# A change to a kernel

A Trainium2 kernel in Tile for eight cores. Each change is traced through the code before it is run; then its result is given, and at the end why.

## The inputs

From the reference program:

~~~python
kernel_name = 'mk_seq_preln_d2_jaxref_r8_4f5690'
~~~

The reference program's inputs, by name, type and shape, before any split over the cores:

~~~text
L0_attn_x: bfloat16 [4, 512, 256]
L0_attn_Wq: bfloat16 [256, 256]
L0_attn_bq: bfloat16 [256]
L0_attn_Wk: bfloat16 [256, 256]
L0_attn_bk: bfloat16 [256]
L0_attn_Wv: bfloat16 [256, 256]
L0_attn_bv: bfloat16 [256]
L0_attn_Wo: bfloat16 [256, 256]
L0_attn_bo: bfloat16 [256]
L0_ffn_router_w: bfloat16 [256, 64]
L0_ffn_router_bias: bfloat16 [64]
L0_ffn_wg: bfloat16 [64, 256, 64]
L0_ffn_wu: bfloat16 [64, 256, 64]
L0_ffn_wd: bfloat16 [64, 64, 256]
L0_ffn_swg: bfloat16 [2, 256, 256]
L0_ffn_swu: bfloat16 [2, 256, 256]
L0_ffn_swd: bfloat16 [2, 256, 256]
L1_attn_gamma: bfloat16 [256]
L1_attn_beta: bfloat16 [256]
L1_attn_W1: bfloat16 [128, 256]
L1_attn_b1: bfloat16 [128]
L1_attn_W2: bfloat16 [64, 128]
L1_attn_b2: bfloat16 [64]
L1_attn_W3: bfloat16 [1, 64]
L1_attn_b3: bfloat16 [1]
L1_attn_Wqkv: bfloat16 [192, 256]
L1_attn_bqkv: bfloat16 [192]
L1_attn_Wout: bfloat16 [256, 64]
L1_attn_bout: bfloat16 [256]
L1_ffn_weight: bfloat16 [256, 256]
L1_ffn_scale_weight: bfloat16 [256]
L1_ffn_bias: bfloat16 [256]
~~~

## The kernel

This version passes the check below. Parts that the changes do not touch are left out, as marked.

~~~python
import contextlib
import concourse.bass as bass
from concourse import mybir
BF = mybir.dt.bfloat16
F16 = mybir.dt.float16
F32 = mybir.dt.float32
I32 = mybir.dt.int32
ACT = mybir.ActivationFunctionType
OP = mybir.AluOpType
AX = mybir.AxisListType
GROUP = [list(range(8))]
NEG = -1.0e30
def input_shard_spec():
    return {"L0_attn_x": (("core_a", "core_b"), None, None)}
def kernel(tc, ins, outs):
# ... lines 16 to 19 left out
    partner = (pid // 2) * 2 + (1 - par)
    def mm(o, pairs, **kw):
        n = len(pairs)
        for i, (l, r) in enumerate(pairs):
            nc.tensor.matmul(o, l, r, start=(i == 0), stop=(i == n - 1), **kw)
    with tc.sbuf_pool(name="c", bufs=1) as C, tc.sbuf_pool(name="w", bufs=2) as W:
        mes = contextlib.ExitStack()
        M = mes.enter_context(tc.sbuf_pool(name="m", bufs=1))
        xin = ins["L0_attn_x"]
        x_sb = C.tile([128, 4, 256], BF, name="x_sb")
        wa = {n: M.tile([128, 2, 256], BF, name=f"wa_{n}") for n in "qkvo"}
        def ld(eng, o, i):
            eng.dma_start(out=o, in_=i)
        def row(n):
            return ins[n][:].rearrange("(o f) -> o f", o=1)
        def col(n):
            return ins[n][:].rearrange("(p o) -> p o", o=1)
        ld(nc.sync, x_sb[:, 0:2, :], xin[0, bass.ds(par * 256, 256), :].rearrange("(t p) f -> p t f", p=128))
        ld(nc.scalar, x_sb[:, 2:4, :], xin[0, bass.ds(256 - par * 256, 256), :].rearrange("(t p) f -> p t f", p=128))
        for n, e in zip("qkvo", (nc.sync, nc.scalar, nc.sync, nc.scalar)):
            ld(e, wa[n][:], ins[f"L0_attn_W{n}"][:, :].rearrange("(p k) f -> p k f", k=2))
        bqk = C.tile([128, 2, 2], BF, name="bqk")
        ld(nc.scalar, bqk[:, 0, :], ins["L0_attn_bq"][:].rearrange("(m p) -> p m", p=128))
        ld(nc.scalar, bqk[:, 1, :], ins["L0_attn_bk"][:].rearrange("(m p) -> p m", p=128))
        rows = C.tile([1, 4, 256], BF, name="rows")
        bvc = C.tile([128, 2], BF, name="bvc")
        ld(nc.sync, bvc[:], ins["L0_attn_bv"][:].rearrange("(p k) -> p k", k=2))
        ld(nc.sync, rows[:, 1, :], row("L0_attn_bo"))
        rw = C.tile([128, 2, 64], BF, name="rw")
        ld(nc.sync, rw[:], ins["L0_ffn_router_w"][:, :].rearrange("(p k) f -> p k f", k=2))
# ... lines 50 to 54 left out
        ld(nc.sync, SG[:].rearrange("p s k f -> p s (k f)"), ins["L0_ffn_swg"][:].rearrange("s (p k) f -> p s (k f)", k=2))
        ld(nc.sync, SU[:].rearrange("p s k f -> p s (k f)"), ins["L0_ffn_swu"][:].rearrange("s (p k) f -> p s (k f)", k=2))
        ld(nc.sync, SD[:], ins["L0_ffn_swd"][:].rearrange("s (m p) d -> p (s m) d", p=128))
# ... lines 58 to 60 left out
        w1n = C.tile([128, 256], BF, name="w1n")
        ld(nc.sync, w1n[:], ins["L1_attn_W1"][:, :])
        w2n = C.tile([64, 128], BF, name="w2n")
        ld(nc.sync, w2n[:], ins["L1_attn_W2"][:, :])
        wqn = C.tile([96, 2, 256], BF, name="wqn")
        ld(nc.sync, wqn[:], ins["L1_attn_Wqkv"][:, :].rearrange("(m p) f -> p m f", p=96))
        won = C.tile([128, 2, 64], BF, name="won")
        ld(nc.sync, won[:], ins["L1_attn_Wout"][:, :].rearrange("(m p) f -> p m f", p=128))
        wfn = C.tile([128, 2, 256], BF, name="wfn")
        ld(nc.sync, wfn[:], ins["L1_ffn_weight"][:, :].rearrange("(m p) f -> p m f", p=128))
        swt = C.tile([128, 2], BF, name="swt")
        ld(nc.sync, swt[:], ins["L1_ffn_scale_weight"][:].rearrange("(m p) -> p m", p=128))
# ... lines 73 to 75 left out
        ld(nc.sync, gb[:, 0, :], ins["L1_attn_gamma"][:].rearrange("(p k) -> p k", k=2))
        ld(nc.sync, gb[:, 1, :], ins["L1_attn_beta"][:].rearrange("(p k) -> p k", k=2))
# ... lines 78 to 81 left out
        for g in range(2):
            ld(nc.sync, b2[64 * g:64 * g + 64, :], col("L1_attn_b2"))
            ld(nc.sync, w3c[64 * g:64 * g + 64, :], ins["L1_attn_W3"][:, :].rearrange("o p -> p o"))
        b3 = C.tile([128, 1], BF, name="b3")
        ld(nc.sync, b3[:], row("L1_attn_b3").to_broadcast([128, 1]))
# ... lines 87 to 89 left out
        for c in range(4):
            e = slice(16 * c, 16 * c + 16)
            for wt, n in ((G, "L0_ffn_wg"), (U, "L0_ffn_wu")):
                stg = M.tile([128, 16, 2, 64], BF, name="stg", bufs=6)
                ld(nc.sync, stg[:].rearrange("p e k f -> p e (k f)"), ins[n][e].rearrange("e (p k) f -> p e (k f)", k=2))
                big.append((wt, e, stg))
            ld(nc.sync, D[:, 8 * c:8 * c + 8, :], ins["L0_ffn_wd"][e].rearrange("(a b) f d -> (b f) a d", b=2))
        kip = tc.keep_in_program_order
        def relayout(a, b):
            for wt, e, stg in big[a:b]:
                kip(nc.gpsimd.tensor_copy(wt[:, :, e, :], stg[:].rearrange("p e k f -> p k e f")))
        id32 = C.tile([128, 128], F32, name="id32")
        nc.gpsimd.memset(id32[:], 1.0)
        nc.gpsimd.affine_select(out=id32[:], in_=id32[:], pattern=[[-1, 128]], compare_op=OP.is_equal, fill=0.0, base=0, channel_multiplier=1)
        half = C.tile([128, 32], F32, name="half")
        nc.gpsimd.memset(half[:], 0.5)
        onec = C.tile([128, 1], F16, name="onec")
        nc.vector.memset(onec[:], 1.0)
        one32 = C.tile([128, 128], F32, name="one32")
        nc.vector.memset(one32[:], 1.0)
        phalf = C.tile([128, 4], F32, name="phalf")
        nc.gpsimd.memset(phalf[:], -0.5)
        id16 = C.tile([128, 128], F16, name="id16")
        nc.vector.tensor_copy(id16[:], id32[:])
        id2 = C.tile([128, 64], F16, name="id2")
        nc.vector.tensor_tensor(id2[:], id16[:, 0:64], id16[:, 64:128], op=OP.add)
        sel = M.tile([128, 64, 64], F16, name="sel")
        def sel_build(a, b):
            nc.scalar.copy(sel[:, a:b, :], id2[:, a:b, None].to_broadcast([128, b - a, 64]))
        sel_build(0, 32)
        idb = C.tile([128, 128], BF, name="idb")
        nc.vector.tensor_copy(idb[:], id32[:])
        idn = C.tile([128, 128], BF, name="idn")
# ... lines 123 to 128 stand in the diff
            st = W.tile([128, n, 6], F32, name=f"st_{name}")
            mv = W.tile([128, n, 2], F32, name=f"mv_{name}")
            rs = W.tile([128, n], F32, name=f"rs_{name}")
            for t in range(n):
                nc.vector.bn_stats(out=st[:, t, :], in_=src(t))
                nc.vector.bn_aggr(out=mv[:, t, :], in_=st[:, t, :])
            nc.gpsimd.tensor_scalar(rs[:], mv[:, :, 1], 1e-5, None, op0=OP.add)
            nc.gpsimd.tensor_tensor(rs[:], rs[:], phalf[:, :n], op=OP.pow)
            return mv, rs
        def ln_apply(o, src, mv, rs, t):
            nc.vector.tensor_scalar(o, src, mv[:, t, 0:1], rs[:, t:t + 1], op0=OP.subtract, op1=OP.mult)
        x1 = C.tile([128, 2, 256], F32, name="x1")
        xThi = C.tile([128, 2, 256], F16, name="xThi")
        xTlo = C.tile([128, 2, 256], BF, name="xTlo")
        combT = C.tile([128, 256], F16, name="combT")
        k4 = C.tile([128, 8, 512], F16, name="k4")
        q4 = C.tile([128, 8, 256], F16, name="q4")
        v4 = C.tile([128, 4, 32, 32], F16, name="v4")
        with tc.psum_pool(name="pa", bufs=2) as PA, tc.sbuf_pool(name="a", bufs=1) as A:
            wz = A.tile([128, 512], BF, name="wz")
            nc.vector.memset(wz[:], 0.0)
            pwz = PA.tile([128, 512], F32, name="pwz", tag="s", bufs=4)
            for _ in range(11):
# ... lines 152 to 156 left out
            for hf in range(2):
                mv, rs = ln_stats(lambda t: x_sb[:, 2 * hf + t, :], 2, "a")
                for t2 in range(2):
                    t = 2 * hf + t2
                    ln_apply(xn[:, t, :], x_sb[:, t, :], mv, rs, t2)
                    for k in range(2):
                        nc.tensor.transpose(pT[:, k, 128 * t:128 * t + 128], xn[:, t, k::2], id32[:])
                o = slice(256 * hf, 256 * hf + 256)
                nc.scalar.copy(aThi[:, :, o], pT[:, :, o])
# ... lines 166 to 177 left out
            def proj(m):
                pq = PA.tile([128, 512], F32, name="pq", tag="s", bufs=4)
                mm(pq[:, :256], [(wa["q"][:, k, 128 * m:128 * m + 128], a[:, k, 0:256]) for k in range(2) for a in (aThi, aTlo)])
                nc.vector.tensor_scalar(qT[:, m, :], pq[:, :256], bqk[:, 0, m:m + 1], 0.5, op0=OP.add, op1=OP.mult)
                pk = PA.tile([128, 512], F32, name="pk", tag="s", bufs=4)
                mm(pk[:], [(wa["k"][:, k, 128 * m:128 * m + 128], a[:, k, :]) for k in range(2) for a in (aThi, aTlo)])
                nc.scalar.activation(kT[:, m, :], pk[:], ACT.Identity, bias=bqk[:, 1, m:m + 1])
            def scores(t, m):
# ... lines 186 to 188 left out
                nc.vector.tensor_reduce(nmax[:, t, 2 * m:2 * m + 2], ps[:], axis=AX.X, op=OP.max, negate=True)
# ... lines 190 to 192 left out
            def vproj(t):
                pv = PA.tile([128, 512], F32, name="pv", tag="s", bufs=4)
                mm(pv[:, :256], [(a[:, k, 128 * t:128 * t + 128], wa["v"][:, k, :]) for k in range(2) for a in (aThi, aTlo)])
                nc.scalar.copy(vhi[:, t, :], pv[:, :256])
                nc.vector.tensor_tensor(vlo[:, t, :], pv[:, :256], vhi[:, t, :], op=OP.subtract)
            def ptrans(t, m):
                pt = PA.tile([128, 2, 4, 128], F16, name="pt", tag="s", bufs=4)
# ... lines 200 to 203 left out
            def avo(t):
                nc.vector.reciprocal(rinv[:, t, :], rsum[:, t, :])
                pf = PA.tile([128, 4, 64], F32, name="pf", tag="s", bufs=4)
                for h in range(4):
                    mm(pf[:, h, :], [(PT[t][:, h, j, :], v[:, j, 64 * h:64 * h + 64]) for j in range(4) for v in (vhi, vlo)])
                nc.vector.tensor_tensor(f32t[:, t, :].rearrange("p (h d) -> p h d", h=4), pf[:], rinv[:, t, :, None].to_broadcast([128, 4, 64]), op=OP.mult)
                pfT = PA.tile([128, 2, 128], F32, name="pfT", tag="s", bufs=4)
                for k in range(2):
                    nc.tensor.transpose(pfT[:, k, :], f32t[:, t, k::2], id32[:])
                fhi = W.tile([128, 2, 128], F16, name="fhi")
                flo = W.tile([128, 2, 128], BF, name="flo")
                nc.scalar.copy(fhi[:], pfT[:])
                nc.vector.tensor_tensor(flo[:], pfT[:], fhi[:], op=OP.subtract)
                po = PA.tile([128, 512], F32, name="po", tag="s", bufs=4)
                mm(po[:, :256], [(a[:, k, :], wa["o"][:, k, :]) for k in range(2) for a in (fhi, flo)])
                nc.vector.tensor_tensor(x1[:, t, :], po[:, :256], xb[:, t, :], op=OP.add)
            bvb = A.tile([128, 2, 128], BF, name="bvb")
            nc.vector.tensor_copy(bvb[:], bvc[:, :, None].to_broadcast([128, 2, 128]))
            pbo = PA.tile([128, 512], F32, name="pbo", tag="s", bufs=4)
# ... lines 223 to 225 left out
            mm(pbo[:, :256], [(bvb[:, k, :], wa["o"][:, k, :]) for k in range(2)] + [(ones[:, :128], rows[:, 1, :])])
            nc.vector.tensor_tensor(xb[:], x_sb[:, 0:2, :], pbo[:, None, 0:256].to_broadcast([128, 2, 256]), op=OP.add)
# ... lines 228 to 242 left out
            pT2 = PA.tile([128, 2, 256], F32, name="pT2", tag="s", bufs=4)
            prb = PA.tile([128, 512], F32, name="prb", tag="s", bufs=4)
            nc.tensor.matmul(prb[:, :64], ones[:, :128], rb_row[:], start=True, stop=True)
            rbb = A.tile([128, 64], F32, name="rbb")
            nc.vector.tensor_copy(rbb[:], prb[:, :64])
            for t in range(2):
                mv, rs = ln_stats(lambda _: x1[:, t, :], 1, "b")
                ln_apply(xn2[:, t, :], x1[:, t, :], mv, rs, 0)
                for k in range(2):
                    nc.tensor.transpose(pT2[:, k, 128 * t:128 * t + 128], xn2[:, t, k::2], id32[:])
                o = slice(128 * t, 128 * t + 128)
                nc.scalar.copy(xThi[:, :, o], pT2[:, :, o])
                nc.vector.tensor_tensor(xTlo[:, :, o], pT2[:, :, o], xThi[:, :, o], op=OP.subtract)
            relayout(3, 8)
            kip(nc.gpsimd.memset(k4[:], 1.0))
            kip(nc.gpsimd.memset(q4[:], 0.0))
            kip(nc.gpsimd.memset(v4[:], 0.0))
            kip(nc.gpsimd.memset(v4[:].rearrange("p j (r s) x -> p (j r) (s x)", r=4)[:, :, 2:2 + 35 * 7 + 1:35], 1.0))
            lgt = C.tile([128, 2, 64], F32, name="lgt")
            lb = C.tile([128, 2, 64], F32, name="lb")
            for t in range(2):
                pl = PA.tile([128, 512], F32, name="pl", tag="s", bufs=4)
                mm(pl[:, :64], [(a[:, k, 128 * t:128 * t + 128], rw[:, k, :]) for k in range(2) for a in (xThi, xTlo)])
                nm = W.tile([128, 1], F32, name="nm")
                nc.vector.tensor_reduce(nm[:], pl[:, :64], axis=AX.X, op=OP.max, negate=True)
                nc.scalar.activation(lgt[:, t, :], pl[:, :64], ACT.Exp, bias=nm[:])
                nc.vector.tensor_tensor(lb[:, t, :], pl[:, :64], rbb[:], op=OP.add)
            sel_build(32, 64)
        def top4(t):
# ... lines 272 to 274 left out
            nc.vector.scalar_tensor_tensor(cm[:], lb[:, t, :], m8[:, 3:4], lgt[:, t, :], op0=OP.is_ge, op1=OP.mult)
            cs = W.tile([128, 1], F32, name="cs")
            nc.vector.reduce_sum(cs[:], cm[:], axis=AX.X)
            nc.vector.reciprocal(cs[:], cs[:])
            nc.vector.tensor_scalar(cm[:], cm[:], cs[:], None, op0=OP.mult)
# ... lines 280 to 283 left out
        w1T = C.tile([128, 2, 128], F32, name="w1T")
# ... lines 285 to 288 left out
        bqe = C.tile([1, 192], F16, name="bqe")
        w2T = C.tile([128, 64], BF, name="w2T")
        wqkT = C.tile([128, 2, 128], F16, name="wqkT")
        wtT = C.tile([128, 2, 192], F16, name="wtT")
# ... lines 293 to 297 left out
        x2 = C.tile([128, 2, 256], F32, name="x2")
        with tc.psum_pool(name="pm", bufs=2, reuse_waits="tile") as PM, tc.psum_pool(name="pmo", bufs=1, reuse_waits="tile") as PMO, tc.sbuf_pool(name="ms", bufs=4, reuse_waits="tile") as MS:
# ... lines 300 to 302 left out
            def gu(un):
                pg = PM.tile([128, 2, 256], F32, name="pg")
                pu = PM.tile([128, 2, 256], F32, name="pu")
                for pd, S_, E_ in ((pg, SG, G), (pu, SU, U)):
                    for i in range(2):
# ... lines 308 to 312 left out
                        mm(pd[:, i, :], [(ws[k], xThi[:, k, :]) for k in range(2)])
                sg = MS.tile([128, 2, 256], F32, name="sg")
                anchor["act"] = nc.scalar.activation(sg[:], pg[:], ACT.Silu).ins
                return pu, sg
            def mul(un, pu, sg):
                if un < 2:
                    hh = MS.tile([128, 2, 256], F16, name="hh")
                    nc.vector.tensor_tensor(hh[:], pu[:], sg[:], op=OP.mult)
                    hhs[un] = hh
                else:
                    su = MS.tile([128, 2, 256], F32, name="su")
                    anchor["dve"] = nc.vector.tensor_tensor(su[:], pu[:], sg[:], op=OP.mult).ins
                    sus[un] = su
            def selm(un):
# ... lines 327 to 331 left out
                nc.vector.tensor_tensor(hh[:], pcb[:], sus[un][:], op=OP.mult)
                hhs[un] = hh
            def down(un):
                for i in range(2):
                    dw = SD[:, 2 * un + i, :] if un < 2 else D[:, 2 * (un - 2) + i, :]
                    for t in range(2):
                        anchor["pe"] = nc.tensor.matmul(acc[t][:, :256], hhs[un][:, i, 128 * t:128 * t + 128], dw, start=(un == 0 and i == 0), stop=(un == n_units - 1 and i == 1)).ins
            gb32 = C.tile([128, 2], F32, name="gb32")
            def prep():
# ... lines 341 to 345 left out
                for k in range(2):
                    nc.tensor.transpose(tp[:, 128 * k:128 * k + 128], w1n[:, k::2], idb[:])
# ... lines 348 to 353 left out
                for k in range(2):
                    nc.vector.tensor_scalar(w1T[:, k, :], tp[:, 128 * k:128 * k + 128], gb32[:, k:k + 1], None, op0=OP.mult)
                nc.scalar.copy(w2T[:], tp[:, 256:320])
                nc.scalar.copy(woT[:], tp[0:64, 768:1024])
                wraw = MS.tile([128, 2, 192], BF, name="wraw", bufs=1)
                for k in range(2):
                    nc.scalar.copy(wraw[:, k, :], tp[:, 384 + 192 * k:384 + 192 * k + 192])
                    nc.scalar.activation(wtT[:, k, :], wraw[:, k, :], ACT.Copy, scale=gb32[:, k:k + 1])
                    for i in range(2):
                        nc.vector.tensor_copy(wqkT[:, k, 64 * i:64 * i + 64].rearrange("p (r d s) -> p r d s", r=4, d=2),
                                              wtT[:, k, 64 * i:64 * i + 64].rearrange("p (r s d) -> p r d s", r=4, s=8))
                pbq = PM.tile([128, 512], F32, name="pbq", tag="pcb")
                mm(pbq[0:1, 0:192], [(gb[:, 1, k:k + 1], wraw[:, k, :]) for k in range(2)] + [(ones[:, 0:1], bqkv[:])])
                nc.vector.tensor_copy(bqe[:], pbq[0:1, 0:192])
                for i in range(2):
                    nc.vector.tensor_copy(bqkr[:, 64 * i:64 * i + 64].rearrange("p (r d s) -> p r d s", r=4, d=2),
                                          bqe[:, 64 * i:64 * i + 64].rearrange("p (r s d) -> p r d s", r=4, s=8))
                kh = wtT[:, :, 64:128].rearrange("p k (h d) -> p k h d", d=2)
                kb = bqe[:, 64:128].rearrange("p (h d) -> p h d", d=2)
                for d in range(2):
                    nc.scalar.copy(wksT[:, :, 32 * d:32 * d + 32], kh[:, :, :, d])
                    nc.scalar.copy(bks[:, 32 * d:32 * d + 32], kb[:, :, d])
                    op = (OP.add, OP.subtract)[d]
# ... lines 377 to 379 left out
                nc.tensor.matmul(pfb[:, 0:256], ones[:, :128], rows[:, 3, :], start=True, stop=True)
                nc.scalar.copy(fbb[:], pfb[:, 0:256])
                wfm = W.tile([128, 2], F32, name="wfm")
                for m in range(2):
                    nc.vector.tensor_scalar(wff[:, m, :], wfn[:, m, :], swt[:, m:m + 1], None, op0=OP.mult)
                    nc.vector.reduce_sum(wfm[:, m:m + 1], wff[:, m, :], axis=AX.X)
                nc.vector.tensor_scalar(wfm[:], wfm[:], 1.0 / 256, None, op0=OP.mult)
# ... lines 387 to 392 left out
                nc.scalar.copy(wfT[:].rearrange("p a b -> p (a b)"), tp2[:, 0:512])
            st = [gu(0), gu(1)]
            cs16 = []
            for t in range(2):
                cs16.append(top4(t))
                mul(t, *st[t])
            for t in range(2):
                pc = PM.tile([128, 1024], F16, name="pc", tag="pcb")
                nc.tensor.transpose(pc[:, :128], cs16[t][:].rearrange("p a b -> p (a b)"), id16[:])
                nc.vector.tensor_copy(combT[:, 128 * t:128 * t + 128], pc[:, :128])
            for un in range(2, n_units + 2):
                if un < n_units:
                    pu_sg = gu(un)
                if 3 <= un <= n_units:
                    selm(un - 1)
                down(un - 2)
                if un < n_units:
                    mul(un, *pu_sg)
                if un == 8:
                    with tc.issue_after(anchor["act"]), tc.issue_after(anchor["dve"]), tc.issue_after(anchor["pe"]):
                        prep()
            for t in range(2):
                nc.vector.tensor_tensor(x2[:, t, :], acc[t][:, :256], x1[:, t, :], op=OP.add)
        mes.close()
# ... lines 417 to 422 stand in the diff
        call = LC.tile([128, 512], F16, name="call")
        af = LC.tile([128, 256], F32, name="af")
        qk16 = LC.tile([128, 512], F16, name="qk16")
# ... lines 426 to 432 stand in the diff
            r2 = B.tile([128, 2, 2], F32, name="r2")
            pT3 = PB.tile([128, 2, 256], F32, name="pT3", tag="s")
            for t in range(2):
                nc.vector.bn_stats(out=st[:, t, :], in_=x2[:, t, :])
                nc.vector.bn_aggr(out=mv[:, t, :], in_=st[:, t, :])
            nc.vector.tensor_scalar(r2[:, 0, :], mv[:, :, 1], 1.0 + 1e-5, 1e-10, op0=OP.mult, op1=OP.add)
            nc.gpsimd.tensor_tensor(r2[:, 0, :], r2[:, 0, :], phalf[:, 0:2], op=OP.pow)
            nc.vector.tensor_scalar(r2[:, 1, :], mv[:, :, 1], 1e-5, None, op0=OP.add)
            kip(nc.gpsimd.tensor_tensor(r2[:, 1, :], r2[:, 1, :], phalf[:, 0:2], op=OP.pow))
            for t in range(2):
                nc.vector.tensor_scalar(xl[:, t, :], x2[:, t, :], mv[:, t, 0:1], r2[:, 0, t:t + 1], op0=OP.subtract, op1=OP.mult)
                for k in range(2):
                    nc.tensor.transpose(pT3[:, k, 128 * t:128 * t + 128], xl[:, t, k::2], id32[:])
# ... lines 446 to 452 stand in the diff
            with tc.collective(replica_groups=GROUP, shared_outs=[every_c[:], every_x[:]], sems=2) as cc:
                s0, s1 = cc.sems
                cc.remote_dma_broadcast_einops(every_c[:], call[:, 0:256], remote_sem=s0, repeat="R p f -> S p R f")
                cc.remote_dma_broadcast_einops(every_x[:], px[0][:], remote_sem=s1, repeat="R p f -> S p R f")
# ... lines 457 to 466 stand in the diff
            def av_tile(t, shape, dt, name):
                return P1.tile(shape, dt, name=name, tag="sim" if t else "av")
            tok = LC.tile([128, 4, 192], F32, name="tok")
            kmx = LC.tile([128, 2], F32, name="kmx")
            kdg = LC.tile([128, 2, 128], F32, name="kdg")
            mtab = LC.tile([128, 256], F32, name="mtab")
            qpn = LC.tile([128, 2, 2, 2, 32], F32, name="qpn")
# ... lines 474 to 489 stand in the diff
                nc.scalar.copy(qk16[:], pq[:])
                for r in range(4):
# ... lines 492 to 542 stand in the diff
                base = 128 * t + 2 * s
                def relu_pair(eng, c4, e, name, bufs):
# ... lines 545 to 556 stand in the diff
                    for e in range(2):
                        nc.tensor.matmul(pz[64 * e:64 * e + 64, ci, :], w2T[:], prq[(2 * cp + ci, e)][:], start=True, stop=True)
                nc.scalar.activation(zts[n // 2][:, 2 * cp:2 * cp + 2, :], pz[:], ACT.Relu, bias=b2[:])
            def third(n):
                if n % 2 == 0:
                    return
                t, s = n // 32, (n % 32) // 2
                if s == 0:
                    psims[t] = P1.tile([128, 512], F32, name="psim", tag="sim")
                for c4 in range(4):
                    nc.tensor.matmul(psims[t][32 * c4:32 * c4 + 32, :], w3big[:, 30 - 2 * s:62 - 2 * s], zts[n // 2][:, c4, :], start=(s == 0), stop=(s == 15), skip_group_check=True)
            def close(t):
                sim = L1.tile([128, 512], F32, name="sim")
                nc.vector.tensor_scalar(sim[:], psims[t][:], b3[:], None, op0=OP.add)
                dg = sim[:, 128 * t:128 * t + 128]
                nc.vector.tensor_tensor(dg, dg, notI[:], op=OP.mult)
                sims[t] = sim
            sels, unTs, slTs, okt = {}, {}, {}, LC.tile([128, 2, 32], F16, name="okt")
            def select(t):
                sim = sims[t]
                wk = L1.tile([128, 512], F32, name="wk")
                m8 = L1.tile([128, 7, 8], F32, name="m8")
                cur = sim
                for r in range(7):
                    nc.vector.max(out=m8[:, r, :], in_=cur[:])
                    yield
                    if r < 6:
                        nc.vector.match_replace(out=wk[:], in_to_replace=m8[:, r, :], in_values=cur[:], imm_value=-3.0e38)
                        cur = wk
                        yield
                sl = LC.tile([128, 512], BF, name=f"sl{t}")
                nc.vector.tensor_scalar(sl[:], sim[:], m8[:, 6, 2:3], None, op0=OP.is_ge)
                sels[t] = sl
                yield
            def flip(t):
                pmt = av_tile(t, [128, 1024], BF, "pmt")
                for j in range(4):
                    nc.tensor.transpose(pmt[:, 128 * j:128 * j + 128], sels[t][:, 128 * j:128 * j + 128], idb[:])
                slT = LC.tile([128, 4, 128], BF, name=f"slT{t}")
                nc.vector.tensor_copy(slT[:].rearrange("p a b -> p (a b)"), pmt[:, :512])
                slTs[t] = slT
            def inverse(t):
                unT = LC.tile([128, 4, 128], BF, name=f"unT{t}")
                nc.scalar.activation(unT[:], slTs[t][:], ACT.Identity, scale=-1.0, bias=1.0)
                unTs[t] = unT
            def true_shift(t):
                mask = L1.tile([128, 512], BF, name="mask")
                nc.vector.tensor_scalar(mask[:], sels[t][:], 1.0, -NEG, op0=OP.subtract, op1=OP.mult)
                mx = L1.tile([128, 4, 8], F32, name="mx")
                junk = L1.tile([128, 512], BF, name="junk")
                for s in range(8):
                    for rp in range(2):
                        pa = at_tile()
                        for ri in range(2):
                            r = 2 * rp + ri
                            nc.tensor.matmul(pa[:, ri, :], q4[32 * r:32 * r + 2, s, 128 * t:128 * t + 128], k4[32 * r:32 * r + 2, s, :], start=True, stop=True)
                        for ri in range(2):
                            r = 2 * rp + ri
                            nc.vector.tensor_tensor_reduce(out=junk[:], in0=pa[:, ri, :], in1=mask[:], scale=1.0, scalar=-3.0e38, op0=OP.add, op1=OP.max, accum_out=mx[:, r, s:s + 1])
                mxn = L1.tile([128, 32], F32, name="mxn")
                nc.vector.tensor_scalar(mxn[:], mx[:].rearrange("p a b -> p (a b)"), -1.0, None, op0=OP.mult)
                put_shift([t], mxn[:])
            def block(t, j, sh, rp, masked):
                pa = at_tile()
                if masked:
                    for ri in range(2):
                        nc.tensor.matmul(pa[:, ri, :].rearrange("p (s i) -> p s i", s=4), idn[:], unTs[t][:, j, None, :].to_broadcast([128, 4, 128]), start=True, stop=False, skip_group_check=True)
                for si in range(4):
                    s = 4 * sh + si
# ... lines 626 to 637 stand in the diff
                    for r in range(4):
                        nc.tensor.matmul(pav[32 * r:32 * r + 32, :128], v4[:, j, 8 * r + 4 * sh + si, :], pes[r // 2][:, r % 2, si, :],
                                         start=first and si == 0, stop=last and si == 3, skip_group_check=True)
            order = [(j, sh) for j in range(4) for sh in range(2)]
            def finish(t, pav):
                avs = L1.tile([128, 128], F32, name="avs")
                nc.vector.tensor_copy(avs[:], pav[:, :128])
                pao = av_tile(t, [128, 512], F32, "pao")
                nc.tensor.transpose(pao[:, :128], avs[:], id32[:])
                yield
                pv3 = pao[:, :128].rearrange("p (r x) -> p r x", r=4)[:, :, 0:24].rearrange("p r (s d) -> p r s d", d=3)
                lsum = L1.tile([128, 4, 8], F32, name="lsum")
                nc.scalar.copy(lsum[:], pv3[:, :, :, 2])
                ri_ = L1.tile([128, 4, 8], F32, name="ri_")
                nc.vector.reciprocal(ri_[:], pv3[:, :, :, 2])
                ao = L1.tile([128, 4, 8, 2], F16, name="ao")
                nc.vector.tensor_tensor(ao[:], pv3[:, :, :, 0:2], ri_[:, :, :, None].to_broadcast([128, 4, 8, 2]), op=OP.mult)
                yield
                ok1 = L1.tile([128, 2, 32], F32, name="ok1")
# ... lines 657 to 659 left out
                nc.gpsimd.tensor_tensor(okt[:, t, :], ok1[:, 0, :], ok1[:, 1, :], op=OP.mult)
                pat = av_tile(t, [128, 1024], F16, "pat2")
# ... lines 662 to 664 left out
                yield
                pou = av_tile(t, [128, 512], F32, "pou")
                mm(pou[:, :256], [(aoT[:], woT[:]), (ones[:, :128], rows[:, 2, :])])
                x3 = L1.tile([128, 1, 256], F32, name="x3")
                nc.vector.tensor_tensor(x3[:, 0, :], pou[:, :256], res[:, t, :], op=OP.add)
                yield
                x3b = L1.tile([128, 256], F32, name="x3b")
                ptf = av_tile(t, [128, 512], F32, "ptf")
                for k in range(2):
                    nc.tensor.transpose(ptf[:, 128 * k:128 * k + 128], x3[:, 0, k::2], id32[:])
                mv, rs = ln_stats(lambda _: x3[:, 0, :], 1, "f")
                xfT = L1.tile([128, 2, 128], F16, name="xfT")
                nc.scalar.copy(xfT[:].rearrange("p a b -> p (a b)"), ptf[:, :256])
                nc.vector.tensor_tensor(x3b[:], x3[:, 0, :], fbb[:], op=OP.add)
                yield
                pfo = av_tile(t, [128, 512], F32, "pfo")
                mm(pfo[:, :256], [(xfT[:, k, :], wfT[:, k, :]) for k in range(2)])
                nc.vector.scalar_tensor_tensor(ysb[:, t, :], pfo[:, :256], rs[:, 0:1], x3b[:], op0=OP.mult, op1=OP.add)
            def run(g):
                for _ in g:
                    pass
            avq = {0: [], 1: []}
            pavs, navs = {}, {0: 0, 1: 0}
            def push(t, j, sh, rp, pe):
                avq[t].append((j, sh, rp, pe))
            def pop_av(t, keep=0):
                while len(avq[t]) - keep >= 2:
                    (j, sh, _, p0), (_, _, _, p1) = avq[t].pop(0), avq[t].pop(0)
                    if navs[t] == 0:
                        pavs[t] = av_tile(t, [128, 512], F32, "pav")
                    av(pavs[t], j, sh, [p0, p1], navs[t] == 0, navs[t] == 7)
                    navs[t] += 1
# ... lines 697 to 754 stand in the diff
            nc.tensor.matmul(pok[0:1, 0:64], onec[:], okt[:].rearrange("p t h -> p (t h)"), start=True, stop=True)
            bad = L1.tile([1, 1], F32, name="bad")
            nc.vector.reduce_sum(bad[:], pok[0:1, 0:64], axis=AX.X)
            badi = L1.tile([1, 1], I32, name="badi")
# ... lines 759 to 765 stand in the diff
                    for b in blocks:
                        push(t, *b, block(t, *b, True))
                        pop_av(t)
                    run(finish(t, pavs[t]))
            everys = [LC.tile([128, 8, 256], BF, name=f"every{t}") for t in range(2)]
            with tc.collective(replica_groups=GROUP, shared_outs=[e[:] for e in everys], sems=2) as cc:
                for t in range(2):
                    cc.remote_dma_broadcast_einops(everys[t][:], ysb[:, t, :], remote_sem=cc.sems[t], repeat="R p f -> S p R f")
                for t in range(2):
                    cc.wait_inc(cc.sems[t], 16, acquire=[everys[t][:]])
            ov = out.rearrange("b (h t p) f -> t p (b h) f", h=2, t=2)
            for t in range(2):
                (nc.sync, nc.scalar)[t].dma_start(out=ov[t], in_=everys[t][:])
        les.close()
~~~

## The check

Each version is built for the chip and then run in the instruction-level simulator with its race detector on. The run must end, and the outputs must be finite and agree with the reference within bounds. A version can fail by a data race, a semaphore race, a deadlock, NaN or inf, wrong values, a read of memory that it has not written, or a refusal by the build. The simulator fills memory that was never written with NaN and refuses most reads of bytes that still belong to an earlier tile. Tile gives a tile its slot at its first write; tiles of one tag take their slots in the order in which the code first writes them, while other ready work may be reordered; a deadlock over slots is found when the kernel is built.

## Change 1, to the kernel above

~~~diff
--- before.py
+++ after.py
@@ -123,6 +123,8 @@
         nc.vector.tensor_scalar(idn[:], id32[:], NEG, None, op0=OP.mult)
         notI = C.tile([128, 128], F32, name="notI")
         nc.vector.tensor_scalar(notI[:], id32[:], -1.0, 1.0, op0=OP.mult, op1=OP.add)
+        ones_w = C.tile([128, 512], BF, name="ones_w")
+        nc.vector.memset(ones_w[:], 1.0)
         ones = C.tile([1, 512], BF, name="ones")
         nc.vector.memset(ones[:], 1.0)
         def ln_stats(src, n, name):
@@ -417,6 +419,7 @@
         les = contextlib.ExitStack()
         LC = les.enter_context(tc.sbuf_pool(name="lc", bufs=1, reuse_waits="tile"))
         res = LC.tile([128, 2, 256], F32, name="res")
+        xi = LC.tile([128, 2, 256], F32, name="xi")
         px = [LC.tile([128, 512], F16, name=f"px{i}") for i in range(2)]
         every_c = LC.tile([128, 8, 256], F16, name="every_c")
         every_x = LC.tile([128, 8, 512], F16, name="every_x")
@@ -426,7 +429,6 @@
         ysb = LC.tile([128, 2, 256], BF, name="ysb")
         with tc.psum_pool(name="pb", bufs=2, reuse_waits="tile") as PB, tc.sbuf_pool(name="bs", bufs=1, reuse_waits="tile") as B:
             xl = B.tile([128, 2, 256], F32, name="xl")
-            xi = B.tile([128, 2, 256], F32, name="xi")
             xlT = B.tile([128, 2, 256], F32, name="xlT")
             st = B.tile([128, 2, 6], F32, name="st_x")
             mv = B.tile([128, 2, 2], F32, name="mv_x")
@@ -446,7 +448,12 @@
             nc.vector.tensor_copy(xlT[:, 0, :], pT3[:, 0, :])
             nc.scalar.copy(xlT[:, 1, :], pT3[:, 1, :])
             ph = PB.tile([128, 512], F32, name="ph", tag="s")
-            mm(ph[:, :256], [(w1T[:, k, :], xlT[:, k, :]) for k in range(2)])
+            for k in range(2):
+                hm = nc.tensor.matmul(ph[:, :256], w1T[:, k, :], xlT[:, k, :], start=(k == 0), stop=(k == 1)).ins
+            pwu = PB.tile([128, 512], F32, name="pwu", tag="u")
+            with tc.issue_after(hm):
+                for _ in range(7):
+                    nc.tensor.matmul(pwu[:], w1n[:, 0:128], ones_w[:], start=True, stop=True)
             nc.vector.tensor_scalar(call[:, 0:256], ph[:, :256], -1.0, None, op0=OP.mult)
             nc.scalar.activation(af[:], ph[:, :256], ACT.Identity, bias=b1[:])
             nc.scalar.copy(px[0][:], xlT[:].rearrange("p k n -> p (k n)"))
@@ -457,10 +464,8 @@
                 cc.wait_inc(s0, 16, acquire=[every_c[:]])
                 cc.wait_inc(s1, 16, acquire=[every_x[:]])
             nc.vector.tensor_copy(call[:, 256:512], every_c[:, bass.ds(partner, 1), :].rearrange("p o f -> p (o f)"))
-            nc.scalar.copy(px[1][:], every_x[:, bass.ds(partner, 1), :].rearrange("p o f -> p (o f)"))
             for t in range(2):
                 nc.vector.tensor_scalar(xi[:, t, :], x2[:, t, :], mv[:, t, 0:1], r2[:, 1, t:t + 1], op0=OP.subtract, op1=OP.mult)
-            kip(nc.gpsimd.tensor_tensor(res[:], x2[:], xi[:], op=OP.add))
         with tc.psum_pool(name="p1", bufs=1, reuse_waits="tile") as P1, tc.sbuf_pool(name="ls", bufs=3, reuse_waits="tile") as LS, tc.sbuf_pool(name="l1", bufs=2, reuse_waits="tile") as L1:
             def at_tile():
                 return P1.tile([128, 2, 512], F32, name="pat", tag="at", bufs=3)
@@ -474,16 +479,23 @@
             qab = LC.tile([128, 2, 2, 32], F32, name="qab")
             alf = LC.tile([128, 2, 8, 32], F32, name="alf")
             obd = LC.tile([128, 3, 64], F32, name="obd")
-            def put_shift(ts, src):
+            def put_ps(ts, src):
+                pm = kvs["pm"] = av_tile(ts[0], [128, 512], F32, "pm4")
+                nc.tensor.transpose(pm[0:32 * len(ts), 0:128], src, id32[:])
+            def put_wr(ts):
                 n = 32 * len(ts)
-                pm = av_tile(ts[0], [128, 512], F32, "pm4")
-                nc.tensor.transpose(pm[0:n, 0:128], src, id32[:])
                 mT = L1.tile([64, 128], F16, name="mT")
-                nc.vector.tensor_copy(mT[0:n, :], pm[0:n, 0:128])
+                nc.vector.tensor_copy(mT[0:n, :], kvs["pm"][0:n, 0:128])
                 for i, t in enumerate(ts):
                     for r in range(4):
                         nc.sync.dma_start(out=q4[32 * r + 2:32 * r + 3, :, 128 * t:128 * t + 128], in_=mT[32 * i + 8 * r:32 * i + 8 * r + 8, :])
-            def qkv():
+            def put_shift(ts, src):
+                put_ps(ts, src)
+                put_wr(ts)
+            kvs = {}
+            def kv_start():
+                nc.scalar.copy(px[1][:], every_x[:, bass.ds(partner, 1), :].rearrange("p o f -> p (o f)"))
+            def kv_qk():
                 pq = av_tile(0, [128, 512], F32, "pqk")
                 for hf in range(2):
                     mm(pq[:, 256 * hf:256 * hf + 256], [(wqkT[:, k, :], px[hf][:, 256 * k:256 * k + 256]) for k in range(2)] + [(bqkr[:], ones[:, 0:256])])
@@ -492,51 +504,54 @@
                     for d in range(2):
                         nc.sync.dma_start(out=q4[32 * r + d:32 * r + d + 1, :, :], in_=qk16[16 * r + 8 * d:16 * r + 8 * d + 8, 0:256])
                         nc.sync.dma_start(out=k4[32 * r + d:32 * r + d + 1, :, :], in_=qk16[64 + 16 * r + 8 * d:64 + 16 * r + 8 * d + 8, :])
-                psk = av_tile(0, [128, 512], F32, "psk")
+            def kv_ks():
+                psk = kvs["psk"] = av_tile(0, [128, 512], F32, "psk")
                 for hf in range(2):
                     mm(psk[:, 256 * hf:256 * hf + 256], [(wksT[:, k, :], px[hf][:, 256 * k:256 * k + 256]) for k in range(2)] + [(bks[:], ones[:, 0:256])])
-                nc.vector.tensor_reduce(kmx[:, 0:1], psk[:], axis=AX.X, op=OP.max)
-                nc.vector.tensor_reduce(kmx[:, 1:2], psk[:], axis=AX.X, op=OP.min, negate=True)
-                yield
-                for j in range(4):
-                    pv = av_tile(0, [128, 512], F32, "pv4")
-                    mm(pv[:, :192], [(px[j // 2][:, 256 * k + 128 * (j % 2):256 * k + 128 * (j % 2) + 128], wtT[:, k, :]) for k in range(2)] + [(ones[:, :128], bqe[:])])
-                    nc.scalar.copy(tok[:, j, :], pv[:, :192])
-                    yield
+            def kv_mx():
+                nc.vector.tensor_reduce(kmx[:, 0:1], kvs["psk"][:], axis=AX.X, op=OP.max)
+                nc.vector.tensor_reduce(kmx[:, 1:2], kvs["psk"][:], axis=AX.X, op=OP.min, negate=True)
+            def kv_tok(h):
+                pv = av_tile(0, [128, 2, 192], F32, "pv4")
+                for j in (2 * h, 2 * h + 1):
+                    mm(pv[:, j % 2, :], [(px[h][:, 256 * k + 128 * (j % 2):256 * k + 128 * (j % 2) + 128], wtT[:, k, :]) for k in range(2)] + [(ones[:, :128], bqe[:])])
+                nc.scalar.copy(tok[:, 2 * h:2 * h + 2, :], pv[:])
+            def kv_dg():
                 for i in range(2):
                     nc.scalar.activation(kdg[:, i, :], id32[:], ACT.Copy, scale=kmx[:, i:i + 1])
+            def kv_tab():
                 pkb = av_tile(0, [128, 512], F32, "pkb")
                 nc.tensor.matmul(pkb[:, 0:256], one32[:], kdg[:].rearrange("p a b -> p (a b)"), start=True, stop=True)
                 nc.scalar.copy(mtab[:], pkb[:, 0:256])
-                yield
+            def kv_v():
                 vs = tok[:, :, 128:192].rearrange("p j (r s d) -> p j r s d", r=4, d=2)
                 for d in range(2):
                     for j in range(4):
-                        nc.gpsimd.tensor_copy(v4[:, j].rearrange("p (r s) x -> p r (s x)", r=4)[:, :, d:d + 35 * 7 + 1:35], vs[:, j, :, :, d])
-                yield
+                        kip(nc.gpsimd.tensor_copy(v4[:, j].rearrange("p (r s) x -> p r (s x)", r=4)[:, :, d:d + 35 * 7 + 1:35], vs[:, j, :, :, d]))
+            def kv_q():
                 qv = tok[:, 0:2, 0:64].rearrange("p t (h d) -> p t d h", d=2)
                 nc.vector.tensor_scalar(qpn[:, 0], qv, 0.0, None, op0=OP.max)
                 nc.vector.tensor_scalar(qpn[:, 1], qv, -1.0, 0.0, op0=OP.mult, op1=OP.max)
                 for d in range(2):
                     nc.vector.tensor_tensor(qab[:, :, d, :], qpn[:, 0, :, 1 - d, :], qpn[:, 1, :, 1 - d, :], op=OP.add)
-                yield
+            def kv_a():
                 for g in range(2):
                     nc.vector.tensor_tensor(alf[:, :, 4 * g:4 * g + 2, :], qpn[:, g], qab[:], op=OP.subtract)
                 rem = alf[:].rearrange("p t (g e) h -> p t g (e h)", g=2)[:, :, :, 0:64]
                 nc.vector.tensor_scalar(rem, rem, 0.0, None, op0=OP.max)
-                yield
+            def kv_b():
                 for slot, g0, g1 in ((2, 0, 0), (3, 0, 1), (6, 1, 1), (7, 1, 0)):
                     nc.vector.tensor_tensor(alf[:, :, slot, :], qpn[:, g0, :, 0, :], qpn[:, g1, :, 1, :], op=OP.min)
-                yield
+            def kv_c():
                 af2 = alf[:].rearrange("p t d h -> p t (d h)")
                 nc.vector.tensor_tensor(af2, af2, mtab[:, None, :].to_broadcast([128, 2, 256]), op=OP.mult)
-                yield
+            def kv_d():
                 nc.vector.tensor_reduce(obd[:, 0, :].rearrange("p (t h) -> p t h", t=2), alf[:].rearrange("p t d h -> p t h d"), axis=AX.X, op=OP.add)
                 nc.vector.tensor_scalar(obd[:, 1, :], obd[:, 0, :], -0.63, None, op0=OP.mult)
                 nc.vector.tensor_scalar(obd[:, 2, :], obd[:, 0, :], -1.0, 80.0 / 0.7071067811865476, op0=OP.mult, op1=OP.add)
                 nc.vector.tensor_tensor(obd[:, 0, :], obd[:, 1, :], obd[:, 2, :], op=OP.min)
-                put_shift(range(2), obd[:, 0, :])
-                yield
+            kv_at = {3: [kv_start], 7: [kv_qk], 11: [kv_ks], 15: [kv_mx], 16: [lambda: kv_tok(0)], 18: [kv_dg], 20: [lambda: kv_tok(1)],
+                     22: [kv_q], 23: [kv_a], 24: [kv_tab, kv_v, kv_b], 28: [kv_c], 29: [kv_d], 30: [lambda: put_ps(range(2), obd[:, 0, :])], 34: [lambda: put_wr(range(2))]}
             zts, psims, sims, prq = {}, {}, {}, {}
             def half(n):
                 t, s, cp = n // 32, (n % 32) // 2, n % 2
@@ -545,12 +560,14 @@
                     pr = LS.tile([128, 512], F16, name=name, bufs=bufs)
                     eng.tensor_scalar(pr[:], call[:], af[:, base + 32 * c4 + e:base + 32 * c4 + e + 1], 0.0, op0=OP.add, op1=OP.max)
                     prq[(c4, e)] = pr
+                pool = n // 2 not in (0, 1, 2, 12)
                 if cp == 0:
                     zts[n // 2] = LS.tile([128, 4, 512], F16, name="zt", bufs=4)
-                    relu_pair(nc.gpsimd, 3, 1, "prp", 4)
+                    if pool:
+                        relu_pair(nc.gpsimd, 3, 1, "prp", 4)
                 for c4 in (2 * cp, 2 * cp + 1):
                     for e in range(2):
-                        if (c4, e) != (3, 1):
+                        if (c4, e) != (3, 1) or not pool:
                             relu_pair(nc.vector, c4, e, "pr", 12)
                 pz = at_tile()
                 for ci in range(2):
@@ -626,12 +643,12 @@
                     for ri in range(2):
                         r = 2 * rp + ri
                         nc.tensor.matmul(pa[:, ri, 128 * si:128 * si + 128], k4[32 * r:32 * r + 3, s, 128 * j:128 * j + 128], q4[32 * r:32 * r + 3, s, 128 * t:128 * t + 128], start=not masked, stop=True, skip_group_check=True)
-                pe = LS.tile([128, 2, 4, 128], BF, name="pe" if masked else "pel", bufs=4 if masked else 10)
+                pe = LS.tile([128, 2, 4, 128], BF, name="pe" if masked else "pel", bufs=6 if masked else 10)
                 nc.scalar.activation(pe[:].rearrange("p a b c -> p (a b c)"), pa[:].rearrange("p a b -> p (a b)"), ACT.Exp, scale=0.7071067811865476)
                 return pe
-            def post(t, j, pe):
-                pm_ = LS.tile([128, 2, 4, 128], BF, name="pem", bufs=4)
-                nc.vector.tensor_tensor(pm_[:].rearrange("p a b c -> p (a b) c"), pe[:].rearrange("p a b c -> p (a b) c"), slTs[t][:, j, None, :].to_broadcast([128, 8, 128]), op=OP.mult)
+            def post(t, j, pe, eng=None):
+                pm_ = LS.tile([128, 2, 4, 128], BF, name="pem", bufs=6)
+                (eng or nc.vector).tensor_tensor(pm_[:].rearrange("p a b c -> p (a b) c"), pe[:].rearrange("p a b c -> p (a b) c"), slTs[t][:, j, None, :].to_broadcast([128, 8, 128]), op=OP.mult)
                 return pm_
             def av(pav, j, sh, pes, first, last):
                 for si in range(4):
@@ -697,58 +714,62 @@
             blocks = [(j, sh, rp) for j, sh in order for rp in range(2)]
             E_ = mybir.EngineType
             with tc.manual_schedule(engines={E_.PE, E_.Activation, E_.DVE}):
-                kv, s0, s1 = qkv(), select(0), select(1)
-                early, b0 = [], list(blocks)
-                b1_ = list(blocks)
-                EARLY = {35, 36, 38, 40, 41, 43, 45, 47}
-                MASKED = {53, 56, 59, 62}
+                s0, s1 = select(0), select(1)
+                early, b0, b1_ = [], list(blocks), list(blocks)
+                EARLY = {37, 38, 39, 40, 42, 43, 44, 46, 47, 48}
+                POSTED = {53, 55, 56, 58, 60, 61}
                 for n in range(64):
                     half(n)
                     if n >= 2:
                         third(n - 2)
-                    if 4 <= n < 32:
-                        next(kv, None)
+                    for f in kv_at.get(n, ()):
+                        f()
                     if n == 34:
                         close(0)
+                    if n == 40:
+                        kip(nc.gpsimd.tensor_tensor(res[:], x2[:], xi[:], op=OP.add))
                     if 35 <= n < 49:
                         next(s0, None)
                     if n == 50:
                         flip(0)
-                    if n == 51:
+                    if n == 52:
                         inverse(0)
                     if n in EARLY:
                         b = b1_.pop(0)
                         early.append((b, block(1, *b, False)))
-                    if n in MASKED:
+                    if n in POSTED:
                         b = b0.pop(0)
-                        push(0, *b, block(0, *b, True))
+                        push(0, *b, post(0, b[0], block(0, *b, False)))
+                    if n in (59, 62):
+                        pop_av(0)
                 third(62)
+                b = b0.pop(0)
+                push(0, *b, block(0, *b, True))
                 third(63)
-                pop_av(0)
                 close(1)
                 run(s1)
                 while b0:
                     b = b0.pop(0)
                     push(0, *b, block(0, *b, True))
                     pop_av(0, 2)
-                b = b1_.pop(0)
-                early.append((b, block(1, *b, False)))
+                flip(1)
+                inverse(1)
                 pop_av(0)
-                b = b1_.pop(0)
-                early.append((b, block(1, *b, False)))
-                flip(1)
+                pw = [(b, post(1, b[0], pe, nc.gpsimd)) for b, pe in early[8:]]
                 f0 = finish(0, pavs[0])
-                while early or b1_:
+                next(f0)
+                late = []
+                for i in range(8):
+                    b, pe = early[i]
+                    push(1, *b, post(1, b[0], pe))
                     if b1_:
                         b = b1_.pop(0)
-                        early.append((b, block(1, *b, False)))
-                    for _ in range(2):
-                        if early:
-                            b, pe = early.pop(0)
-                            push(1, *b, post(1, b[0], pe))
+                        late.append((b, block(1, *b, True)))
+                    pop_av(1, 1)
                     next(f0, None)
-                    pop_av(1, 2)
                 run(f0)
+                for b, pe in late + pw:
+                    push(1, *b, pe)
                 pop_av(1)
                 run(finish(1, pavs[1]))
             pok = av_tile(0, [128, 512], F32, "pok")
@@ -759,7 +780,6 @@
             nc.vector.tensor_scalar(badi[:], bad[:], 8192.0, None, op0=OP.is_lt)
             flag = nc.values_load(badi[:], min_val=0, max_val=1)
             with tc.If(flag > 0):
-                inverse(1)
                 for t in range(2):
                     true_shift(t)
                     navs[t] = 0
~~~

### Trace

1. Hunks in order.
- Adds `ones_w`, [128,512] BF in C, 1 KiB per partition, with a vector memset.
- Moves `xi` from pool B to LC (2 KiB).
- Unrolls the `ph` matmuls, keeps the last as `hm`, and adds seven matmuls into `pwu`, a new PSUM tag `u` in PB.
- Moves the `px[1]` copy into `kv_start`, and the `res` add to n == 40.
- Splits `qkv()` into functions called from `kv_at`; `put_shift` becomes `put_ps` and `put_wr`; two `pv4` products share one tile.
- `half`: for n // 2 in (0, 1, 2, 12), relu pair (3,1) moves to Vector under tag `pr`.
- Tag `pe` goes from 4 to 6 buffers, `pem` from 4 to 6, and `pel` stays at 10. `post` gains an engine argument.
- The schedule has new `EARLY`, a `POSTED` set that replaces `MASKED`, and a new tail; `inverse(1)` moves out of the If.

2. Is the warm-up legal? `w1n[:, 0:128]` is [128,128] BF and `ones_w[:]` is [128,512] BF, so the output is 128 × 512 fp32, exactly one 2 KiB bank. The Trainium skill's PSUM page allows one matmul output at most one bank. `w1n` is loaded by DMA and `ones_w` by its memset. Each of the seven has start=True and stop=True, and nobody reads `pwu`. The visible PB tags, `s` and `u` at two buffers each, take four banks. `hm` is the k = 1 matmul, so `issue_after` has an instruction that already exists. Nothing fails here.

3. Do the moved reads still have their bytes? `xi` is written by Vector inside the PB/B block, where `mv` and `r2` live, and now outlives B because LC closes at `les.close()`. At n == 40 GpSimd reads `x2` and `xi`, all in SBUF, and writes `res`; the reader is `finish`, first stepped after the n loop. `px[1]` is written at n = 3 and first read by `kv_qk` at n = 7. `every_x` sits in LC. These reads are covered.

4. Do the kv pieces collide in tag `av`, which has one slot in P1 (bufs=1)? The sequence is `pqk` at 7, read in the same call by `qk16`; `psk` at 11, read at 15; `pv4` at 16, read in the call; `pv4` at 20; `pkb` at 24, read in the call; `pm4` at 30, read at 34 by `put_wr`. No other `av` tile is first written between 11 and 15 or between 30 and 34. `flip(0)` takes `pmt` at 50. The new `pv4` is 2 × 192 × 4 = 1536 bytes, inside a bank, and its two groups are issued one after the other on disjoint columns. `mtab` (24) precedes `kv_c` (28); `tok` is complete at 20, before `kv_q` at 22. This ordering holds.

5. Does `sim` hold? `psims[0]` is first written in `third(1)` at n = 3, finishes in `third(31)` at n = 33, and is read by `close(0)` at n = 34. `psims[1]` starts in `third(33)` at n = 35. One slot suffices.

6. Relu pairs without the pool: for n = 0 and 1, cp = 0 writes pairs (0,0) to (1,1), and cp = 1 writes (2,0) to (3,1), all on Vector, since `(c4, e) != (3, 1) or not pool` is then true. That makes eight `pr` tiles per pair of n against 12 slots, consumed by the matmuls of the same `half`. `prq[(3,1)]` is refreshed before its read.

7. Now the exp tiles. The allocation is `name="pe" if masked else "pel", bufs=6 if masked else 10`. `EARLY` holds 37, 38, 39, 40, 42, 43, 44, 46, 47, 48: ten entries, each running `early.append((b, block(1, *b, False)))`. With masked False, these are `pel` tiles 1 to 10, and they fill all ten slots by n = 48. Is any freed before n = 53? The only reader of an early tile is `post(1, ...)`. That appears as `pw = [... for b, pe in early[8:]]` and as the loop over `early[i]`, both after `flip(1)`, beyond the n loop. So none is free at 53.

8. What runs at n = 53? `push(0, *b, post(0, b[0], block(0, *b, False)))`. This block is also unmasked, so its tile is `pel` number 11. The ScalarE activation into it needs the slot of `pel` number 1, which `early[0]` still owns until the Vector `post(1, b[0], pe)` at i = 0 of the tail loop.

9. Could that wait merely be long? In the earlier code an eleventh `pel` also appeared: eight in the loop, two after it, and one at the head of the while. There, Vector's next relevant work was `post` on `early[0]`, which did not need the eleventh tile, so the wait resolved. Here the order differs. The region is `tc.manual_schedule(engines={E_.PE, E_.Activation, E_.DVE})`, so these three engines follow the written order.
- Activation at n = 53 waits for the Vector `post` of `early[0]`.
- Vector's next `post(0, ...)` at n = 53 reads tile 11, which Activation has not written, and it stands ahead of `post(1, early[0])` in Vector's order.
- Independently, Activation cannot reach the later `zts` relus (n = 54 to 63), so `third(63)`, `close(1)`, `select(1)`, `flip(1)`, and therefore `slTs[1]`, which `post(1, ...)` reads, never come.
That is a closed cycle, and it has two routes.

10. Could the missing lines of `block` free something? They precede the tile call and concern the matmuls; an early tile's release needs its last reader, and that is `post`. The tag is shared because both unmasked uses have the literal name `pel`. Five more posted blocks (55, 56, 58, 60, 61) would want further slots, making the demand 16 against 10.

11. Remaining counts, briefly. `pem`: four posted tiles exist by 58, popped at 59, and two more at 60 and 61, popped at 62; six slots cover that. In the tail, two `pw` tiles stay live and at most three or so rotate. `late` has 16 − 10 = 6 `pe` tiles against six slots. `avq[1]` receives early 0 to 7, late 10 to 15, then 8 and 9: pairs match and `navs` reaches 7. `inverse(1)` precedes the masked late blocks, and the fallback If reads `unTs[1]` made there. SBUF growth is a few 2 KiB tiles, and the total cannot be formed from the printed lines.

12. Weighing: the one fault found is certain on every schedule the manual order permits, and it is a slot cycle on tag `pel`, ten slots filled by n = 48 and an eleventh needed at n = 53 by work ahead of the release. Tile finds such a cycle at build, before any value could differ. The forecast is a deadlock.

Verdict before the run: it deadlocks (chance of passing: 4 in 100).

### Result

The version deadlocked.

~~~text
concourse.bass_interp.DeadlockException: Deadlock detected!
Tile prp_2554 (needed by I-2555, InstTensorScalarPtr from kernel.py::561) is waiting for a slot of tag 'prp' (without tag= or offset=, a tile's tag is its name) of pool 'ls' (bufs=4); all of that tag's slots are held by prp_2324, prp_2370, prp_2416, prp_2495.
Tile pel_2319 (needed by I-2320, InstActivation from kernel.py::647) is waiting for a slot of tag 'pel' (without tag= or offset=, a tile's tag is its name) of pool 'ls' (bufs=10); all of that tag's slots are held by pel_1923, pel_1952, pel_1980, pel_2010, pel_2056, pel_2084, pel_2113, pel_2159, pel_2187, pel_2217.
If the tiles on a line above must be live at the same time, raise bufs= for their tag or give some of them another tag.
Core 0, ins I-2322, InstTensorTensor from kernel.py::651 deadlocked waiting for instruction I-2320, InstActivation from kernel.py::647 to complete in instruction I-2322
Core 0, ins I-2327, InstTensorScalarPtr from kernel.py::561 deadlocked waiting for instruction I-2322, InstTensorTensor from kernel.py::651 to start in instruction I-2327
Core 0, ins I-2329, InstTensorScalarPtr from kernel.py::561 deadlocked waiting for instruction I-2327, InstTensorScalarPtr from kernel.py::561 to start in instruction I-2329
Core 0, ins I-2331, InstTensorScalarPtr from kernel.py::561 deadlocked waiting for instruction I-2329, InstTensorScalarPtr from kernel.py::561 to start in instruction I-2331
Core 0, ins I-2335, InstMatmult from kernel.py::575 deadlocked waiting for instruction I-2327, InstTensorScalarPtr from kernel.py::561 to complete in instruction I-2335
Core 0, ins I-2336, InstMatmult from kernel.py::575 deadlocked waiting for instruction I-2329, InstTensorScalarPtr from kernel.py::561 to complete in instruction I-2336
Core 0, ins I-2336, InstMatmult from kernel.py::575 deadlocked waiting for instruction I-2335, InstMatmult from kernel.py::575 to start in instruction I-2336
Core 0, ins I-2337, InstMatmult from kernels/t
~~~

## Trying a fix

Steps 7 to 9 found it: pel_2319, written by I-2320, is the n = 53 `POSTED` tile, and the ten listed holders are the `early` tiles. A repair must give posted tiles slots outside `pel`; tag `pe`, equal in shape and idle then, costs no space.

~~~diff
--- before.py
+++ after.py
@@ -644,5 +644,5 @@
                         r = 2 * rp + ri
                         nc.tensor.matmul(pa[:, ri, 128 * si:128 * si + 128], k4[32 * r:32 * r + 3, s, 128 * j:128 * j + 128], q4[32 * r:32 * r + 3, s, 128 * t:128 * t + 128], start=not masked, stop=True, skip_group_check=True)
-                pe = LS.tile([128, 2, 4, 128], BF, name="pe" if masked else "pel", bufs=6 if masked else 10)
+                pe = LS.tile([128, 2, 4, 128], BF, name="pe" if masked or t == 0 else "pel", bufs=6 if masked or t == 0 else 10)
                 nc.scalar.activation(pe[:].rearrange("p a b c -> p (a b c)"), pa[:].rearrange("p a b -> p (a b)"), ACT.Exp, scale=0.7071067811865476)
                 return pe
~~~

Only the ten early blocks of t = 1 now use `pel`. Each posted `pe` tile is released by the Vector `post` right behind it; later at most four masked tiles of t = 0 are live, and `late` takes six after these are popped. `pem` peaks at five of six. No space is added. The `prp` wait should vanish with the stalled matmuls. The risk left is a fault in the tail, which the first run never reached. Chance of passing: 87 in 100.

The patched version passed the check.

The run confirms that taking the posted tiles off `pel` ends the deadlock and that no tail fault fails the check; the patched version was not run on a chip. It cures the fault and gives up no part of the change: the choice by `t` keeps `pel` for the early blocks. "A repair must give posted tiles slots outside `pel`" is too strong: an eleventh `pel` slot would also break the cycle, for 2 KiB per partition.

## Why change 1 failed

The deciding rule is that tiles of one pool that have one name, and no tag= or offset=, share that tag's slots, so once the slots are full a request can never be served if every release depends, through data or the fixed order of an engine, on the work that the request feeds. The message states the sharing, and `tc.manual_schedule` fixes the order. Before the change the in-loop blocks for `t = 0` were masked and used `pe`, so they asked for no `pel` slot, and the loop's eight early tiles left two slots spare.

On a chip. The build stops while the instructions are being ordered, so no program exists and nothing reaches a chip.

The trace in hindsight. Step 8 names the wrong release: any freed `pel` slot would do, and the first release written is the GpSimd `post` of `early[8:]`, not the Vector one of `early[0]`. GpSimd is outside the manual order, but the second route of step 9, through `slTs[1]`, still blocks that release; the forecast stands. Step 9 repeats the error where it says that Activation waits for the Vector `post` of `early[0]`. Step 10 speaks of missing lines of `block`, but the printed kernel has them, the tile call included. Steps 7 to 9 decided it. Step 10's demand of 16 against 10 adds ten early and six posted tiles, but these need not be live together: each posted tile is released by its own `post`, so eleven slots would do. Step 9 rightly separates the earlier eleventh tile, whose release was next on Vector. The `prp` wait was not foreseen. The patched version's pass settles the doubts on `xi`, tag `av`, `pwu`, `pem` and SBUF space for this check. Step 11 could form no full space total, because lines are left out.

To carry over. When a call is switched to another branch of an expression that picks a tile's name, count every live tile of that tag, including ones held in lists. Then check that, when the slots are full, at least one release does not depend on the next request, either through data or through the fixed order of an engine.
